# A change to a kernel

A Trainium2 kernel in Tile for eight cores. Each change is traced through the code before it is run; then its result is given, and at the end why.

## The reference

~~~python
import numpy as np
import jax
import jax.numpy as jnp
def _softmax(x, axis=-1):
    return jax.nn.softmax(x, axis=axis)
def _gelu(x):
    return jax.nn.gelu(x, approximate=True)
def _silu(x):
    return jax.nn.silu(x)
def _sigmoid(x):
    return jax.nn.sigmoid(x)
def _layernorm(x, axis=-1, eps=1e-5):
    m = jnp.mean(x, axis=axis, keepdims=True)
    v = jnp.var(x, axis=axis, keepdims=True)
    return (x - m) / jnp.sqrt(v + eps)
def _scatter_add(tgt, idx, src, axis=0):
    return tgt.at[idx].add(src)
def _segment_sum(src, seg, n):
    return jax.ops.segment_sum(src, seg, n)
kernel_name = 'mk_adj_preln_d2_adj_512_a20f2c'
def setup_float32(seed: int = 0):
    np.random.seed(seed)
    _w = jnp.asarray
    def _rec_inputs():
        import jax
        import jax.numpy as jnp
        _gk = jax.random.key(0)
        x = -0.0002928 + 1 * jax.random.normal(jax.random.fold_in(_gk, 1), (4096, 512), jnp.float32)
        _a = jax.random.bernoulli(jax.random.fold_in(_gk, 2), 0.00390625, (4096, 4096))
        _a = jnp.logical_or(_a, jnp.swapaxes(_a, -1, -2))
        _a = jnp.logical_or(_a, jnp.eye(4096, dtype=bool))
        _af = _a.astype(jnp.float32)
        _af = _af * jax.random.uniform(jax.random.fold_in(_gk, 3), (4096, 4096), jnp.float32, 0.05, 1)
        adj = _af
        return x, adj
    x, adj = _rec_inputs()
    def _L0_gnn_setup():
        import jax, jax.numpy as jnp
        import numpy as np
        N = 8192
        D = 512
        key = jax.random.key(0)
        k_h, k_a, k_q, k_k, k_v = jax.random.split(key, 5)
        H = jax.random.normal(k_h, (N, D), dtype=jnp.float32)
        A = jax.random.uniform(k_a, (N, N), dtype=jnp.float32)
        W_Q = jax.random.uniform(k_q, (D, D), dtype=jnp.float32)
        W_K = jax.random.uniform(k_k, (D, D), dtype=jnp.float32)
        W_V = jax.random.uniform(k_v, (D, D), dtype=jnp.float32)
        return {'H': H, 'A': A, 'W_Q': W_Q, 'W_K': W_K, 'W_V': W_V}
    _L0_gnn_all = _L0_gnn_setup()
    _L0_gnn_in = {k: v for k, v in _L0_gnn_all.items() if k in ('W_Q', 'W_K', 'W_V', )}
    del _L0_gnn_all
    def _L1_gnn_setup():
        import jax, jax.numpy as jnp
        import numpy as np
        N, DIN, F, H = (4096, 512, 64, 8)
        EPS = float(np.finfo(np.float64).eps)
        key = jax.random.key(0)
        ks = jax.random.split(key, 6)
        scale_k = (6.0 / (DIN + F)) ** 0.5
        scale_a = (6.0 / (F + 1)) ** 0.5
        return {'x': jax.random.normal(ks[0], (N, DIN), jnp.float32), 'adj': jax.random.normal(ks[1], (N, N), jnp.float32), 'kernels': jax.random.uniform(ks[2], (H, DIN, F), jnp.float32, -scale_k, scale_k), 'attn_self': jax.random.uniform(ks[3], (H, F), jnp.float32, -scale_a, scale_a), 'attn_neigh': jax.random.uniform(ks[4], (H, F), jnp.float32, -scale_a, scale_a), 'biases': jnp.zeros((H, F), jnp.float32)}
    _L1_gnn_all = _L1_gnn_setup()
    _L1_gnn_in = {k: v for k, v in _L1_gnn_all.items() if k in ('kernels', 'attn_self', 'attn_neigh', 'biases', )}
    del _L1_gnn_all
    return {
        "x": x,
        "adj": adj,
        "L0_gnn_W_Q": _L0_gnn_in["W_Q"],
        "L0_gnn_W_K": _L0_gnn_in["W_K"],
        "L0_gnn_W_V": _L0_gnn_in["W_V"],
        "L1_gnn_kernels": _L1_gnn_in["kernels"],
        "L1_gnn_attn_self": _L1_gnn_in["attn_self"],
        "L1_gnn_attn_neigh": _L1_gnn_in["attn_neigh"],
        "L1_gnn_biases": _L1_gnn_in["biases"],
    }
def reference_float32(x, adj, L0_gnn_W_Q, L0_gnn_W_K, L0_gnn_W_V, L1_gnn_kernels, L1_gnn_attn_self, L1_gnn_attn_neigh, L1_gnn_biases):
    import jax
    import jax.numpy as jnp
    def _L0_gnn_ref(H, A, W_Q, W_K, W_V):
        import jax, jax.numpy as jnp
        import numpy as np
        N = 8192
        D = 512
        scale = 1.0 / jnp.sqrt(jnp.asarray(H.shape[1], dtype=H.dtype))
        HQ = H @ W_Q
        HK = H @ W_K
        scores = jnp.einsum('nd,md->nm', HQ, HK)
        scores = scores * A * scale
        attn = jax.nn.softmax(scores, axis=1)
        return attn @ (H @ W_V)
    def _L1_gnn_ref(x, adj, kernels, attn_self, attn_neigh, biases):
        import jax, jax.numpy as jnp
        import numpy as np
        N, DIN, F, H = (4096, 512, 64, 8)
        EPS = float(np.finfo(np.float64).eps)
        mask = (adj > 0).astype(x.dtype)
        outs = []
        for h in range(kernels.shape[0]):
            feats = x @ kernels[h]
            a_s = feats @ attn_self[h]
            a_n = feats @ attn_neigh[h]
            diff = a_s[:, None] - a_n[None, :]
            dense = jnp.exp(-(diff * diff)) * mask
            dense = dense / (dense.sum(axis=1, keepdims=True) + EPS)
            outs.append(dense @ feats + biases[h])
        out = jnp.concatenate(outs, axis=-1)
        return jax.nn.relu(out)
    h = jnp.maximum(_layernorm(x, axis=-1), 0.0)
    x = x + _L0_gnn_ref(h, adj, L0_gnn_W_Q, L0_gnn_W_K, L0_gnn_W_V)
    h = jnp.maximum(_layernorm(x, axis=-1), 0.0)
    x = x + _L1_gnn_ref(h, adj, L1_gnn_kernels, L1_gnn_attn_self, L1_gnn_attn_neigh, L1_gnn_biases)
    return x
_drawn_inputs = setup_float32
def setup_float32(seed=0):
    import zlib
    import numpy as np
    out = dict(_drawn_inputs(seed))
    spreads = {'L1_gnn_biases': (0.0, 0.8)}
    factors = {'L0_gnn_W_Q': 8.0,
     'L0_gnn_W_K': 7.871,
     'L1_gnn_kernels': 8.0,
     'L1_gnn_attn_self': 8.0,
     'L1_gnn_attn_neigh': 8.0}
    for name, (base, spread) in spreads.items():
        noise = np.random.default_rng([zlib.crc32(name.encode()), seed]).standard_normal(out[name].shape)
        drawn = base * np.exp(spread * noise) if base else spread * noise
        out[name] = jnp.asarray(drawn.astype(out[name].dtype))
    for name, factor in factors.items():
        out[name] = (out[name] * factor).astype(out[name].dtype)
    return out
def setup_inputs():
    return {k: jnp.asarray(v).astype(jnp.bfloat16) for k, v in setup_float32(0).items()}
def reference(**inputs):
    out = reference_float32(**{k: v.astype(jnp.float32) for k, v in inputs.items()})
    return jax.tree.map(lambda v: v.astype(jnp.bfloat16), out)
~~~

## The kernel

This version passes the check below.

~~~python
import math
import concourse.bass as bass
import concourse.tile as tile
from concourse import mybir
from concourse.masks import make_identity
F32 = mybir.dt.float32
BF = mybir.dt.bfloat16
I16 = mybir.dt.int16
AF = mybir.ActivationFunctionType
OP = mybir.AluOpType
AX = mybir.AxisListType
PSUM = bass.MemoryType.PSUM
N, D, H, F = 4096, 512, 8, 64
R = 512
NT = 4
MT = 32
W65 = F + 1
FE = H * W65
PW = FE + 128
GROUPS = [list(range(8))]
LN_EPS = 1e-5
EPS = float(2.0**-52)
C_ERF = 4.0 / math.sqrt(math.pi)
def input_shard_spec():
    return {"x": (("core_a", "core_b", "hbm"), None), "adj": (("core_a", "core_b", "hbm"), None)}
def kernel(tc, ins, outs):
    nc = tc.nc
    x, adj = ins["x"], ins["adj"]
    wq, wk, wv = ins["L0_gnn_W_Q"], ins["L0_gnn_W_K"], ins["L0_gnn_W_V"]
    kern, a_self, a_neigh, bias = (
        ins["L1_gnn_kernels"], ins["L1_gnn_attn_self"], ins["L1_gnn_attn_neigh"], ins["L1_gnn_biases"],
    )
    out = outs[0]
    GATHER = "R p f -> S p R f"
    ENG = {mybir.EngineType.PE, mybir.EngineType.Activation, mybir.EngineType.DVE}
    PB = 8 * PW * 2
    HB = 24 * 1024
    EB = HB + 32 * 1024
    NB = EB + 16 * 1024
    GB = NB + 32 * 1024
    MB = GB + 4096
    BANK = 2048
    EH = 4
    with (
        tc.tile_pool(name="keep", bufs=1) as keep,
        tc.tile_pool(name="keep_a", bufs=1) as keep_a,
        tc.tile_pool(name="wk0", bufs=2) as wk0,
        tc.tile_pool(name="ps", bufs=1, space=PSUM) as ps,
    ):
        order = tc.manual_schedule(engines=ENG)
        order.__enter__()
        xl = [keep.tile([128, D], BF, name=f"xl{t}") for t in range(NT)]
        for t in range(NT):
            (nc.sync, nc.scalar)[t % 2].dma_start(out=xl[t][:], in_=x[t * 128:(t + 1) * 128, :])
        identb = keep.tile([128, 128], BF, name="identb")
        identf = keep.tile([128, 128], F32, name="identf")
        eps_t = keep.tile([128, 2], F32, name="eps_t")
        mhalf = keep.tile([128, 2], F32, name="mhalf")
        nc.vector.memset(eps_t[:], LN_EPS)
        nc.vector.memset(mhalf[:], -0.5)
        zeros = keep_a.tile([128, 512], BF, name="zeros", offset=MB + 8192)
        nc.vector.memset(zeros[:], 0.0)
        make_identity(nc, identf[:])
        nc.vector.tensor_copy(identb[:], identf[:])
        wq_s = keep_a.tile([128, 4, D], BF, name="wq_s", offset=0)
        wk_s = keep_a.tile([128, 4, D], BF, name="wk_s", offset=4096)
        wkT = keep_a.tile([128, 4, D], BF, name="wkT", offset=8192)
        hqT = keep_a.tile([128, 4, R], BF, name="hqT", offset=12288)
        hTl = keep_a.tile([128, 4, 4, 128], BF, name="hTl", offset=16384)
        hl = keep_a.tile([128, 4, D], BF, name="hl", offset=20480)
        hTp = [keep_a.tile([128, 8, 4, 128], BF, name=f"hTp{c}", offset=HB + c * 8192) for c in range(NT)]
        hnp = [keep_a.tile([128, 8, D], BF, name=f"hnp{c}", offset=NB + c * 8192) for c in range(NT)]
        gT = keep_a.tile([128, 4, R], BF, name="gT", offset=GB)
        x2 = keep.tile([128, NT, D], F32, name="x2")
        pays = [keep.tile([128, PW], BF, name=f"pay{t}") for t in range(NT)]
        biasb = keep.tile([128, H * F], BF, name="biasb")
        idx = keep.tile([128, 1], F32, name="idx")
        idn = keep.tile([128, 1], F32, name="idn")
        hidx = keep.tile([128, H], F32, name="hidx")
        selS = keep.tile([128, H], F32, name="selS")
        selN = keep.tile([128, H], F32, name="selN")
        cS = keep.tile([128, 1], F32, name="cS")
        cN = keep.tile([128, 1], F32, name="cN")
        split = keep.tile([96, R], BF, name="split")
        kcat = keep.tile([128, 4, H, F], BF, name="kcat")
        w96 = keep.tile([128, 4, 96], F32, name="w96")
        wv_s = keep.tile([128, 4, D], BF, name="wv_s")
        def ln_scalars(*batches):
            outs_ = []
            for srcs in batches:
                n = len(srcs)
                st = wk0.tile([128, n, 6], F32, name="st")
                mv = wk0.tile([128, n, 2], F32, name="mv")
                rs = wk0.tile([128, n], F32, name="rs")
                ve = wk0.tile([128, n], F32, name="ve")
                nm = wk0.tile([128, n], F32, name="nm")
                for i, src in enumerate(srcs):
                    nc.vector.bn_stats(st[:, i, :], src)
                    nc.vector.bn_aggr(mv[:, i, :], st[:, i, :])
                nc.gpsimd.tensor_tensor(ve[:], mv[:, :, 1], eps_t[:, 0:n], op=OP.add)
                nc.gpsimd.tensor_tensor(rs[:], ve[:], mhalf[:, 0:n], op=OP.pow)
                if n == 1:
                    nc.gpsimd.tensor_scalar(nm[:], mv[:, :, 0], rs[:, 0:1], -1.0, op0=OP.mult, op1=OP.mult)
                outs_.append((n, mv, rs, nm))
            for n, mv, rs, nm in outs_:
                if n > 1:
                    nc.vector.scalar_tensor_tensor(nm[:], mv[:, :, 0], -1.0, rs[:], op0=OP.mult, op1=OP.mult)
            return [(rs[:, i:i + 1], nm[:, i:i + 1]) for n, mv, rs, nm in outs_ for i in range(n)]
        def weave(order, **gens):
            for ch in order.replace(" ", ""):
                if ch == "c":
                    with tc.high_priority():
                        next(gens[ch], None)
                else:
                    next(gens[ch], None)
        def pt_tile():
            return ps.tile([128, 8, 128], BF, name="pt", bufs=2, offset=0)
        nc.sync.dma_start(out=wk_s[:], in_=wk[:, :].rearrange("(k p) d -> p k d", p=128))
        nc.sync.dma_start(out=wq_s[:], in_=wq[:, :].rearrange("(k p) d -> p k d", p=128))
        def load_adj(t):
            adjs.append(wk0.tile([128, N], BF, name="adjt", bufs=2))
            nc.sync.dma_start(out=adjs[t][:], in_=adj[t * 128:(t + 1) * 128, :])
        att = keep_a.tile([128, 2, H * F], BF, name="att", offset=MB)
        adjs = [wk0.tile([128, N], BF, name="adjt", bufs=2)]
        nc.sync.dma_start(out=adjs[0][:], in_=adj[0:128, :])
        def wk_tr(d):
            pt = pt_tile()
            for i in range(4):
                nc.tensor.transpose(pt[:, i, :], wk_s[:, i, d * 128:(d + 1) * 128], identb[:])
            nc.scalar.copy(wkT[:, d, :], pt[:, 0:4, :].rearrange("p a b -> p (a b)"))
        for k in range(4):
            nc.sync.dma_start(
                out=kcat[:, k, :, :], in_=kern[:, k * 128:(k + 1) * 128, :].rearrange("h p f -> p h f"))
        for i, a in enumerate((a_self, a_neigh)):
            nc.sync.dma_start(
                out=att[:, i, :], in_=a[:, :].flatten().unsqueeze(0).to_broadcast([128, H * F]))
        def warm(n):
            pw = ps.tile([128, 512], F32, name="warm", offset=7 * BANK)
            for _ in range(n):
                nc.tensor.matmul(pw[:], zeros[:, 0:128], zeros[:], start=True, stop=True)
        warm(13)
        lns = ln_scalars([xl[0][:], xl[1][:]], [xl[2][:], xl[3][:]])
        for t in range(NT):
            rs, nm = lns[t]
            nc.scalar.activation(hl[:, t, :], xl[t][:], AF.Relu, bias=nm, scale=rs)
        for t in range(NT):
            pt = pt_tile()
            for k in range(4):
                nc.tensor.transpose(pt[:, k, :], hl[:, t, k * 128:(k + 1) * 128], identb[:])
            nc.vector.tensor_copy(hTl[:, t, :, :], pt[:, 0:4, :])
            warm(1)
        with tc.collective(
            replica_groups=GROUPS, shared_outs=[a[:] for a in (*hTp, *hnp)], sems=8) as cc:
            for c in range(NT):
                cc.remote_dma_broadcast_einops(
                    hTp[c][:].rearrange("p r k n -> p r (k n)"), hTl[:, c, :, :].rearrange("p k n -> p (k n)"),
                    remote_sem=cc.sems[c], repeat=GATHER)
            for c in range(NT):
                cc.remote_dma_broadcast_einops(hnp[c][:], hl[:, c, :], remote_sem=cc.sems[4 + c], repeat=GATHER)
            for c in range(NT):
                cc.wait_inc(cc.sems[c], 16, acquire=[hTp[c][:]])
            for c in range(NT):
                cc.wait_inc(cc.sems[4 + c], 16, acquire=[hnp[c][:]])
        def prep():
            nc.gpsimd.iota(
                idx[:], pattern=[[0, 1]], base=0, channel_multiplier=1, allow_small_or_imprecise_dtypes=True)
            nc.gpsimd.iota(
                hidx[:], pattern=[[1, H]], base=0, channel_multiplier=0, allow_small_or_imprecise_dtypes=True)
            for b in (32, 64):
                nc.vector.tensor_scalar(idx[b:b + 32, :], idx[b:b + 32, :], float(-b), None, op0=OP.add)
            nc.vector.tensor_scalar(idn[:], idx[:], -8.0, None, op0=OP.add)
            nc.vector.tensor_scalar(selS[:], hidx[:], idx[:, 0:1], None, op0=OP.is_equal)
            nc.vector.tensor_scalar(selN[:], hidx[:], idn[:, 0:1], None, op0=OP.is_equal)
            nc.vector.tensor_reduce(cS[:], selS[:], axis=AX.X, op=OP.add)
            nc.vector.tensor_reduce(cN[:], selN[:], axis=AX.X, op=OP.add, negate=True)
            nc.gpsimd.memset(w96[:], 0.0)
            yield
            for k in range(4):
                for i in range(2):
                    pr = keep_a.tile([128, H, F], F32, name="pr", offset=MB + 2048, bufs=2)
                    nc.gpsimd.tensor_tensor(
                        pr[:], kcat[:, k, :, :], att[:, i, :].rearrange("p (h f) -> p h f", f=F), op=OP.mult)
                    nc.vector.tensor_reduce(w96[:, k, i * 8:i * 8 + 8], pr[:], axis=AX.X, op=OP.add)
                nc.gpsimd.tensor_copy(w96[:, k, 32:48], w96[:, k, 0:16])
                nc.gpsimd.tensor_copy(w96[:, k, 64:80], w96[:, k, 0:16])
                yield
            for t in range(NT):
                nc.gpsimd.memset(pays[t][:, 0:FE], 1.0)
                nc.gpsimd.memset(pays[t][:, FE:], 0.0)
        def proj(w, src, dst, between=None):
            for d in range(4):
                pu = ps.tile([128, R], F32, name="pu", bufs=2, offset=2 * BANK)
                for k in range(4):
                    nc.tensor.matmul(pu[:], w[:, k, d * 128:(d + 1) * 128], src(k), start=k == 0, stop=k == 3)
                if d % 2 == 0:
                    nc.vector.tensor_copy(dst[:, d, :], pu[:])
                else:
                    last = nc.scalar.copy(dst[:, d, :], pu[:])
                if between is not None:
                    between(d)
            return last
        pg = prep()
        next(pg)
        gate = proj(wq_s, lambda k: hTl[:, :, k, :], hqT, wk_tr)
        with tc.issue_after(gate.ins):
            adjs.append(wk0.tile([128, N], BF, name="adjt", bufs=2))
            nc.scalar.dma_start(out=adjs[1][:], in_=adj[128:256, :])
            nc.scalar.dma_start(out=wv_s[:], in_=wv[:, :].rearrange("(k p) d -> p k d", p=128))
            nc.scalar.dma_start(
                out=biasb[:], in_=bias[:, :].flatten().unsqueeze(0).to_broadcast([128, H * F]))
        proj(wkT, lambda k: hqT[:, k, :], gT)
        maskT = keep_a.tile([128, MT, R], BF, name="maskT", offset=MB)
        def masks(t):
            av = adjs[t][:].rearrange("p (r q) -> p r q", r=8)
            lo, hi = av[:, 0:4, :], av[:, 4:8, :]
            nc.vector.tensor_scalar(lo, lo, 0.0, None, op0=OP.is_gt)
            nc.vector.tensor_scalar(hi, hi, 0.0, 16.0, op0=OP.is_gt, op1=OP.mult)
            yield
            nc.vector.tensor_tensor(lo, lo, hi, op=OP.add)
            yield
            nc.vector.tensor_scalar(av[:, 2:4, :], av[:, 2:4, :], 4.0, None, op0=OP.mult)
            nc.vector.tensor_tensor(av[:, 0:2, :], av[:, 0:2, :], av[:, 2:4, :], op=OP.add)
            nc.vector.tensor_scalar(av[:, 1, :], av[:, 1, :], 2.0, None, op0=OP.mult)
            nc.vector.tensor_tensor(av[:, 0, :], av[:, 0, :], av[:, 1, :], op=OP.add)
            yield
            pt = pt_tile()
            for c in range(4):
                nc.tensor.transpose(pt[:, c, :], av[:, 0, c * 128:(c + 1) * 128], identb[:])
            packed = wk0.tile([128, 4, 128], I16, name="packed", bufs=1)
            nc.vector.tensor_copy(packed[:], pt[:, 0:4, :])
            yield
            mv = maskT[:].bitcast(I16).rearrange("p (c r) n -> p r c n", r=8)
            for r in range(8):
                nc.vector.tensor_scalar(
                    mv[:, r, :, t * 128:(t + 1) * 128], packed[:], 14 - r, 0x4000,
                    op0=OP.logical_shift_left, op1=OP.bitwise_and)
                if r in (3, 7):
                    yield
        scale = 1.0 / math.sqrt(D)
        st_ = {}
        def scores(t):
            sas = []
            mx = wk0.tile([128, 4], F32, name="mx")
            nmx = wk0.tile([128, 1], F32, name="nmx")
            sm = wk0.tile([128, 4], F32, name="sm")
            av = adjs[t][:].rearrange("p (r c n) -> p c r n", r=8, c=NT)
            st_[t] = (sas, nmx, sm, [])
            for c in range(4):
                pss = ps.tile([128, 8, 128], F32, name="pss", bufs=2, offset=4 * BANK)
                for hh in range(2):
                    for k in range(4):
                        nc.tensor.matmul(
                            pss[:, hh * 4:(hh + 1) * 4, :], gT[:, k, t * 128:(t + 1) * 128],
                            hTp[c][:, hh * 4:(hh + 1) * 4, k, :], start=k == 0, stop=k == 3)
                sa = keep_a.tile([128, 8, 128], F32, name="sa", bufs=4, offset=EB)
                sas.append(sa)
                nc.vector.tensor_tensor_reduce(
                    sa[:], pss[:], av[:, c, :, :], scale, -3.0e38, OP.mult, OP.max, mx[:, c:c + 1])
                if c == 3:
                    nc.vector.tensor_reduce(nmx[:], mx[:], axis=AX.X, op=OP.max, negate=True)
                yield
        def exp(t, c):
            sas, nmx, sm, p = st_[t]
            pc = wk0.tile([128, 8, 128], BF, name="p", bufs=4)
            p.append(pc)
            nc.scalar.activation(
                pc[:], sas[c][:], AF.Exp, bias=nmx[:, 0:1], scale=1.0, accum_out=sm[:, c:c + 1])
        def attend(t, nxt):
            p = st_[t][3]
            pu = ps.tile([128, D], F32, name="pU", offset=3 * BANK)
            st_[t] += (pu,)
            pTs = []
            def tr(c):
                pt = pt_tile()
                for r in range(8):
                    nc.tensor.transpose(pt[:, r, :], p[c][:, r, :], identb[:])
                pT = wk0.tile([128, 8, 128], BF, name="pT", bufs=3)
                nc.scalar.copy(pT[:], pt[:])
                pTs.append(pT)
            def mm(c):
                for r in range(8):
                    nc.tensor.matmul(
                        pu[:], pTs[c][:, r, :], hnp[c][:, r, :], start=c + r == 0, stop=c == 3 and r == 7)
            for c in range(5):
                if c < 4:
                    tr(c)
                    yield
                    if nxt is not None and c > 0:
                        exp(nxt, c - 1)
                if c > 0:
                    mm(c - 1)
                    yield
            if nxt is not None:
                exp(nxt, 3)
        def chain(t):
            sm, pu = st_[t][2], st_[t][4]
            rsm = wk0.tile([128, 1], F32, name="rsm")
            nc.vector.tensor_reduce(rsm[:], sm[:], axis=AX.X, op=OP.add)
            nc.vector.reciprocal(rsm[:], rsm[:])
            u = keep_a.tile([128, D], BF, name="u", offset=20736)
            nc.vector.tensor_scalar(u[:], pu[:], rsm[:, 0:1], None, op0=OP.mult)
            yield
            pt = pt_tile()
            for k in range(4):
                nc.tensor.transpose(pt[:, k, :], u[:, k * 128:(k + 1) * 128], identb[:])
            uT = keep_a.tile([128, 4, 128], BF, name="uT", offset=21760)
            nc.scalar.copy(uT[:], pt[:, 0:4, :])
            yield
            po = ps.tile([128, D], F32, name="po", offset=2 * BANK)
            for k in range(4):
                nc.tensor.matmul(po[:], uT[:, k, :], wv_s[:, k, :], start=k == 0, stop=k == 3)
            nc.vector.tensor_tensor(x2[:, t, :], po[:], xl[t][:], op=OP.add)
            ((rs, nm),) = ln_scalars([x2[:, t, :]])
            yield
            h2 = wk0.tile([128, D], F32, name="h2", bufs=1)
            nc.scalar.activation(h2[:], x2[:, t, :], AF.Relu, bias=nm, scale=rs)
            yield
            ptf = ps.tile([128, 4, 128], F32, name="ptf", offset=2 * BANK)
            for k in range(4):
                nc.tensor.transpose(ptf[:, k, :], h2[:, k * 128:(k + 1) * 128], identf[:])
            h2Tf = wk0.tile([128, 4, 128], F32, name="h2Tf", bufs=1)
            h2Tb = keep_a.tile([128, 4, 128], BF, name="h2Tb", offset=22784)
            nc.vector.tensor_copy(h2Tf[:], ptf[:])
            nc.scalar.copy(h2Tb[:], h2Tf[:])
            yield
            pa = ps.tile([96, 128], F32, name="pt", bufs=2, offset=0)
            for k in range(4):
                nc.tensor.matmul(pa[:], w96[:, k, :], h2Tf[:, k, :], start=k == 0, stop=k == 3)
            pf = ps.tile([128, D], F32, name="pf", offset=2 * BANK)
            for k in range(4):
                nc.tensor.matmul(
                    pf[:], h2Tb[:, k, :], kcat[:, k, :, :].rearrange("p h f -> p (h f)"),
                    start=k == 0, stop=k == 3)
            nc.scalar.copy(
                pays[t][:, 0:FE].rearrange("p (h w) -> p h w", w=W65)[:, :, 0:F],
                pf[:].rearrange("p (h f) -> p h f", f=F))
            sl = slice(t * 128, (t + 1) * 128)
            sp = split[:, sl]
            r1 = wk0.tile([96, 128], F32, name="r1", bufs=1)
            mid = wk0.tile([96, 128], BF, name="mid", bufs=1)
            nc.vector.tensor_copy(sp, pa[:])
            nc.vector.tensor_tensor(r1[:], pa[:], sp, op=OP.subtract)
            nc.vector.tensor_copy(mid[:], r1[:])
            nc.vector.tensor_copy(split[32:64, sl], mid[32:64, :])
            nc.vector.tensor_tensor(split[64:96, sl], r1[64:96, :], mid[64:96, :], op=OP.subtract)
            nc.vector.tensor_scalar(
                pays[t][0:96, FE:], sp, cN[0:96, 0:1], cS[0:96, 0:1], op0=OP.mult, op1=OP.add)
            yield
        pieces = [((0, 1), 0, 4), ((2, 3), 0, 4), ((4, 5), 0, 4), ((6,), 0, 4), ((7,), 0, 3), ((7,), 3, 1)]
        full = [(g, min(3, MT - g), 0, NT) for g in range(0, MT, 3)]
        late = [(0, 12, 3, 1), (12, 12, 3, 1), (24, 3, 0, NT), (27, 3, 0, NT), (30, 2, 0, NT)]
        first = [(g, 4, 0, 2) for g in range(0, 16, 4)]
        second = [(0, 8, 2, 1), (8, 8, 2, 1)] + [(g, 2, 0, 3) for g in range(16, 24, 2)]
        early = [
            [(h, *g) for h in (0, 1) for g in first] + [(h, *g) for h in range(2, EH) for g in first],
            [(h, *g) for h in range(2, EH) for g in second] + [(h, *g) for h in (0, 1) for g in second],
        ]
        accs, rsels = {}, {}
        stage, pend, fresh, nz = [], [], set(), [0]
        def rsel_for(h, lo, hi):
            if h not in rsels:
                rsels[h] = keep_a.tile([96, R], BF, name="rsel", bufs=4, offset=EB + 12288)
            nc.vector.tensor_scalar(
                rsels[h][:, lo:hi], split[:, lo:hi], selS[0:96, h:h + 1], selN[0:96, h:h + 1],
                op0=OP.mult, op1=OP.add)
        def group_z(h, j0, n, t0, nt, one_bank, last):
            w = nt * 128
            e = keep_a.tile([128, 3 * R], BF, name="e", bufs=3, offset=HB + 2 * PB)
            ev = e[:, 0:n * w].rearrange("p (n w) -> p n w", w=w)
            if one_bank:
                sub = 512 // w
                for i in range(0, n, sub):
                    k = min(sub, n - i)
                    z = ps.tile([128, 512], F32, name="ze", bufs=3, offset=4 * BANK)
                    for q in range(k):
                        j = j0 + i + q
                        nc.tensor.matmul(
                            z[:, q * w:(q + 1) * w], payall[j // 8][0:96, j % 8, FE:],
                            rsels[h][:, t0 * 128:t0 * 128 + w], start=True, stop=True)
                    nc.scalar.activation(
                        e[:, i * w:(i + k) * w], z[:, 0:k * w], AF.Derivative_Erf)
            else:
                z = ps.tile([128, 3 * 512], F32, name=f"z{nz[0] % 2}", offset=(4 * BANK, 0)[nz[0] % 2])
                nz[0] += 1
                zv = z[:, 0:n * w].rearrange("p (n w) -> p n w", w=w)
                zs = [z[:, i * w:(i + 1) * w] for i in range(n)]
                for i in range(n):
                    j = j0 + i
                    nc.tensor.matmul(
                        zs[i], payall[j // 8][0:96, j % 8, FE:], rsels[h][:, t0 * 128:t0 * 128 + w],
                        start=True, stop=True)
                nc.scalar.activation(ev, zv, AF.Derivative_Erf)
            stage.append((h, j0, n, t0, nt, ev, last))
        def group_mask():
            h, j0, n, t0, nt, ev, last = stage.pop(0)
            w = nt * 128
            m = keep_a.tile([128, 3 * R], BF, name="m", bufs=4, offset=EB)
            mv = m[:, 0:n * w].rearrange("p (n w) -> p n w", w=w)
            nc.vector.tensor_tensor(mv, ev, maskT[:, j0:j0 + n, t0 * 128:t0 * 128 + w], op=OP.mult)
            pend.append((h, j0, n, t0, nt, mv, last))
        def acc_of(h, t):
            if h < 2:
                bank, n, slot = (7, 6, h * 3 + t) if t < 3 else (3, 2, h)
            elif h < EH and not part:
                bank, n, slot = 3, 6, (h - 2) * 3 + t
            else:
                bank, n, slot = (3, 7)[h % 2], NT, t
            if bank not in accs:
                accs[bank] = ps.tile([128, n, W65], F32, name=f"acc{bank}", offset=bank * BANK)
                fresh.add(bank)
            return bank, accs[bank], slot
        def group_main():
            h, j0, n, t0, nt, mv, last = pend.pop(0)
            for i in range(n):
                j = j0 + i
                for q in range(nt):
                    bank, acc, slot = acc_of(h, t0 + q)
                    nc.tensor.matmul(
                        acc[:, slot, :], mv[:, i, q * 128:(q + 1) * 128],
                        payall[j // 8][:, j % 8, h * W65:(h + 1) * W65],
                        start=bank in fresh, stop=last is not None and i == n - 1, skip_group_check=True)
                    fresh.discard(bank)
            return None if last is None else (h, last)
        def flush(keep_n):
            while len(stage) > min(1, keep_n):
                group_mask()
            while len(pend) > max(keep_n - 1, 0):
                done = group_main()
                if done is not None:
                    fin.append(finish(*done))
            for f in list(fin):
                if next(f, 1) or keep_n == 0:
                    for _ in f:
                        pass
                    fin.remove(f)
        def finish(h, i):
            heads, p0, pn = pieces[i]
            pe = p0 + pn
            hs = slice(h * F, (h + 1) * F)
            if h < 2:
                segs = [(accs[7][:, h * 3:h * 3 + 3, :], 0, 3), (accs[3][:, h:h + 1, :], 3, 1)]
                if h == 1:
                    accs.clear()
            else:
                bank = (3, 7)[h % 2]
                acc = accs[bank]
                if pe == NT:
                    accs.pop(bank)
                segs = [(acc[:, p0:pe, :], p0, pn)]
            rush = h == 1 or h == H - 1
            if not rush:
                yield 0
            if 2 <= h < EH:
                total = keep_a.tile([128, NT, W65], F32, name="total", offset=22784)
                nc.vector.tensor_tensor(
                    total[:, 0:3, :], acc[:, 0:3, :], part[0][:, (h - 2) * 3:(h - 1) * 3, :], op=OP.add)
                nc.vector.tensor_copy(total[:, 3, :], acc[:, 3, :])
                segs = [(total[:], 0, NT)]
                yield 0
            den = wk0.tile([128, NT], F32, name="den")
            y = keep_a.tile([128, NT, F], F32, name="y", bufs=2, offset=20736)
            dst = mine[i][:, :, heads.index(h), :]
            for a, t, n in segs:
                nc.vector.tensor_scalar(den[:, t:t + n], a[:, :, F], EPS * C_ERF, None, op0=OP.add)
            nc.vector.reciprocal(den[:, p0:pe], den[:, p0:pe])
            if not rush:
                yield 0
            if pn == 1:
                nc.vector.scalar_tensor_tensor(
                    y[:, p0, :], acc[:, p0, 0:F], den[:, p0:pe], biasb[:, hs], op0=OP.mult, op1=OP.add)
            else:
                for a, t, n in segs:
                    nc.vector.tensor_tensor(
                        y[:, t:t + n, :], a[:, :, 0:F], den[:, t:t + n].unsqueeze(2).to_broadcast([128, n, F]),
                        op=OP.mult)
                if h < H - 1:
                    yield 0
                nc.vector.tensor_tensor(
                    y[:, p0:pe, :], y[:, p0:pe, :], biasb[:, hs].unsqueeze(1).to_broadcast([128, pn, F]), op=OP.add)
                if h < H - 1:
                    yield 0
            nc.vector.scalar_tensor_tensor(
                dst, y[:, p0:pe, :], 0.0, x2[:, p0:pe, hs], op0=OP.max, op1=OP.add)
            if h == heads[-1]:
                ship(i)
        s0, s1, s2, s3 = (scores(t) for t in range(4))
        m0, m1, m2, m3 = (masks(t) for t in range(4))
        a0, a1, a2, a3 = attend(0, 1), attend(1, 2), attend(2, 3), attend(3, None)
        c0, c1, c2, c3 = (chain(t) for t in range(4))
        weave("sspspsp", s=s0, p=pg)
        for c in range(4):
            exp(0, c)
        weave("sspmsmp", s=s1, m=m0, p=pg)
        weave("ttstmttm", t=a0, s=s1, m=m0)
        load_adj(2)
        weave("tmtmnttn", t=a0, m=m0, n=m1)
        order.__exit__(None, None, None)
        weave("cscscsttcs", s=s2, c=c0, t=a1)
        weave("tnctnt", t=a1, c=c0, n=m1)
        load_adj(3)
        weave("tncttntt", t=a1, c=c0, n=m1)
        weave("cscscsttcs", s=s3, c=c1, t=a2)
        payall = [
            keep_a.tile([128, 8, PW], BF, name=f"payall{t}", offset=(0, PB, HB, HB + PB)[t]) for t in range(NT)]
        with tc.collective(
            replica_groups=GROUPS, shared_outs=[a[:] for a in payall], sems=4) as cc:
            def send(t):
                cc.remote_dma_broadcast_einops(payall[t][:], pays[t][:], remote_sem=cc.sems[t], repeat=GATHER)
            def recv(t):
                cc.wait_inc(cc.sems[t], 16, acquire=[payall[t][:]])
            send(0)
            weave("tcmtmtcmtmtmtmtt", t=a2, c=c1, m=m2)
            dummy = wk0.tile([128, 1], F32, name="dummy")
            nc.scalar.activation(dummy[:], st_[3][2][:, 0:1], AF.Derivative_Erf)
            send(1)
            recv(0)
            recv(1)
            fin, part = [], []
            def early_groups():
                for lo, hi, groups in ((0, 256, early[0]), (256, 384, early[1])):
                    for h in range(EH):
                        rsel_for(h, lo, hi)
                    for g in groups:
                        group_z(*g, True, None)
                        flush(3)
                        if groups is early[1] and g[0] < 2 and not part and all(q[0] < 2 for q in stage + pend):
                            sums = keep.tile([128, 6, W65], F32, name="sums")
                            nc.vector.tensor_copy(sums[:], accs.pop(3)[:])
                            part.append(sums)
                        yield
            eg = early_groups()
            weave("cttneectneectnteeecteneeectteeeecee", t=a3, c=c2, n=m3, e=eg)
            send(2)
            recv(2)
            weave("cncnenceeeceeceec", c=c3, n=m3, e=eg)
            for _ in eg:
                pass
            for g in (s0, s1, s2, s3, c0, c1, c2, c3, a0, a1, a2, a3, m0, m1, m2, m3, pg):
                assert not list(g)
            order = tc.manual_schedule(engines=ENG)
            order.__enter__()
            send(3)
            recv(3)
        sizes = [1024 * pn * len(g) for g, p0, pn in pieces]
        every_at = [sum(sizes[:i]) for i in range(len(pieces))]
        every = [
            keep_a.tile([128, 8, pn * len(g) * F], BF, name=f"every{i}", offset=NB + every_at[i])
            for i, (g, p0, pn) in enumerate(pieces)]
        mine = [
            keep_a.tile([128, pn, len(g), F], BF, name=f"mine{i}", offset=GB + every_at[i] // 8)
            for i, (g, p0, pn) in enumerate(pieces)]
        with tc.collective(
            replica_groups=GROUPS, shared_outs=[a[:] for a in every], sems=len(pieces)) as cc:
            def ship(i):
                cc.remote_dma_broadcast_einops(
                    every[i][:], mine[i][:].rearrange("p t h f -> p (t h f)"), remote_sem=cc.sems[i], repeat=GATHER)
            for h in range(EH):
                rsel_for(h, 384, 512)
            work = [(0, g) for g in late[0:2]] + [(1, g) for g in late[0:2]]
            work += [(0, g) for g in late[2:]] + [(1, g) for g in late[2:]]
            work += [(h, g) for h in range(2, EH) for g in late]
            work += [(h, g) for h in range(EH, H - 1) for g in full]
            work += [(H - 1, (g, n, 0, 2)) for g, n in ((0, 6), (6, 6), (12, 5), (17, 5), (22, 5), (27, 5))]
            work += [(H - 1, (g, n, 2, 1)) for g, n in ((0, 11), (11, 11), (22, 10))]
            work += [(H - 1, (g, n, 3, 1)) for g, n in ((0, 11), (11, 11), (22, 6), (28, 4))]
            for q, (h, g) in enumerate(work):
                if g[0] == 24 and EH - 2 < h < H - 1 and h + 1 not in rsels:
                    rsel_for(h + 1, 0, R)
                last = None
                if g[0] + g[1] == MT:
                    last = next((
                        i for i, (heads, p0, pn) in enumerate(pieces)
                        if h in heads and p0 + pn == g[2] + g[3]), None)
                group_z(h, *g, False, last)
                flush(2 if (h, g[2]) == (H - 1, 3) else 3)
            flush(0)
            for i, (g, p0, pn) in enumerate(pieces):
                cc.wait_inc(cc.sems[i], 16, acquire=[every[i][:]])
                cols = out[:, g[0] * F:(g[-1] + 1) * F].rearrange("(r t p) d -> p r t d", r=8, p=128)
                src = every[i][:].rearrange("p r (t d) -> p r t d", t=pn)
                if pn == NT:
                    nc.sync.dma_start(
                        out=cols.rearrange("p r t d -> p (r t) d"), in_=src.rearrange("p r t d -> p (r t) d"))
                else:
                    for q in range(pn):
                        nc.sync.dma_start(out=cols[:, :, p0 + q, :], in_=src[:, :, q, :])
        order.__exit__(None, None, None)
~~~

## The check

Each version is built for the chip and then run in the instruction-level simulator with its race detector on. The run must end, and the outputs must be finite and agree with the reference within bounds. A version can fail by a data race, a semaphore race, a deadlock, NaN or inf, wrong values, a read of memory that it has not written, or a refusal by the build. The simulator fills memory that was never written with NaN and refuses most reads of bytes that still belong to an earlier tile. Tile gives a tile its slot at its first write; tiles of one tag take their slots in the order in which the code first writes them, while other ready work may be reordered; a deadlock over slots is found when the kernel is built.

## Change 1, to the kernel above

~~~diff
--- before.py
+++ after.py
@@ -69,7 +69,7 @@
         hTl = keep_a.tile([128, 4, 4, 128], BF, name="hTl", offset=16384)
         hl = keep_a.tile([128, 4, D], BF, name="hl", offset=20480)
         hTp = [keep_a.tile([128, 8, 4, 128], BF, name=f"hTp{c}", offset=HB + c * 8192) for c in range(NT)]
-        hnp = [keep_a.tile([128, 8, D], BF, name=f"hnp{c}", offset=NB + c * 8192) for c in range(NT)]
+        hvp = [keep_a.tile([128, 8, D], BF, name=f"hvp{c}", offset=NB + c * 8192) for c in range(NT)]
         gT = keep_a.tile([128, 4, R], BF, name="gT", offset=GB)
         x2 = keep.tile([128, NT, D], F32, name="x2")
         pays = [keep.tile([128, PW], BF, name=f"pay{t}") for t in range(NT)]
@@ -120,6 +120,7 @@
         def load_adj(t):
             adjs.append(wk0.tile([128, N], BF, name="adjt", bufs=2))
             nc.sync.dma_start(out=adjs[t][:], in_=adj[t * 128:(t + 1) * 128, :])
+        nc.sync.dma_start(out=wv_s[:], in_=wv[:, :].rearrange("(k p) d -> p k d", p=128))
         att = keep_a.tile([128, 2, H * F], BF, name="att", offset=MB)
         adjs = [wk0.tile([128, N], BF, name="adjt", bufs=2)]
         nc.sync.dma_start(out=adjs[0][:], in_=adj[0:128, :])
@@ -149,18 +150,15 @@
                 nc.tensor.transpose(pt[:, k, :], hl[:, t, k * 128:(k + 1) * 128], identb[:])
             nc.vector.tensor_copy(hTl[:, t, :, :], pt[:, 0:4, :])
             warm(1)
-        with tc.collective(
-            replica_groups=GROUPS, shared_outs=[a[:] for a in (*hTp, *hnp)], sems=8) as cc:
-            for c in range(NT):
-                cc.remote_dma_broadcast_einops(
-                    hTp[c][:].rearrange("p r k n -> p r (k n)"), hTl[:, c, :, :].rearrange("p k n -> p (k n)"),
-                    remote_sem=cc.sems[c], repeat=GATHER)
-            for c in range(NT):
-                cc.remote_dma_broadcast_einops(hnp[c][:], hl[:, c, :], remote_sem=cc.sems[4 + c], repeat=GATHER)
-            for c in range(NT):
-                cc.wait_inc(cc.sems[c], 16, acquire=[hTp[c][:]])
-            for c in range(NT):
-                cc.wait_inc(cc.sems[4 + c], 16, acquire=[hnp[c][:]])
+        gather_cm = tc.collective(
+            replica_groups=GROUPS, shared_outs=[a[:] for a in (*hTp, *hvp)], sems=8)
+        gather = gather_cm.__enter__()
+        for c in range(NT):
+            gather.remote_dma_broadcast_einops(
+                hTp[c][:].rearrange("p r k n -> p r (k n)"), hTl[:, c, :, :].rearrange("p k n -> p (k n)"),
+                remote_sem=gather.sems[c], repeat=GATHER)
+        for c in range(NT):
+            gather.wait_inc(gather.sems[c], 16, acquire=[hTp[c][:]])
         def prep():
             nc.gpsimd.iota(
                 idx[:], pattern=[[0, 1]], base=0, channel_multiplier=1, allow_small_or_imprecise_dtypes=True)
@@ -205,7 +203,6 @@
         with tc.issue_after(gate.ins):
             adjs.append(wk0.tile([128, N], BF, name="adjt", bufs=2))
             nc.scalar.dma_start(out=adjs[1][:], in_=adj[128:256, :])
-            nc.scalar.dma_start(out=wv_s[:], in_=wv[:, :].rearrange("(k p) d -> p k d", p=128))
             nc.scalar.dma_start(
                 out=biasb[:], in_=bias[:, :].flatten().unsqueeze(0).to_broadcast([128, H * F]))
         proj(wkT, lambda k: hqT[:, k, :], gT)
@@ -280,7 +277,7 @@
             def mm(c):
                 for r in range(8):
                     nc.tensor.matmul(
-                        pu[:], pTs[c][:, r, :], hnp[c][:, r, :], start=c + r == 0, stop=c == 3 and r == 7)
+                        pu[:], pTs[c][:, r, :], hvp[c][:, r, :], start=c + r == 0, stop=c == 3 and r == 7)
             for c in range(5):
                 if c < 4:
                     tr(c)
@@ -297,19 +294,8 @@
             rsm = wk0.tile([128, 1], F32, name="rsm")
             nc.vector.tensor_reduce(rsm[:], sm[:], axis=AX.X, op=OP.add)
             nc.vector.reciprocal(rsm[:], rsm[:])
-            u = keep_a.tile([128, D], BF, name="u", offset=20736)
-            nc.vector.tensor_scalar(u[:], pu[:], rsm[:, 0:1], None, op0=OP.mult)
-            yield
-            pt = pt_tile()
-            for k in range(4):
-                nc.tensor.transpose(pt[:, k, :], u[:, k * 128:(k + 1) * 128], identb[:])
-            uT = keep_a.tile([128, 4, 128], BF, name="uT", offset=21760)
-            nc.scalar.copy(uT[:], pt[:, 0:4, :])
-            yield
-            po = ps.tile([128, D], F32, name="po", offset=2 * BANK)
-            for k in range(4):
-                nc.tensor.matmul(po[:], uT[:, k, :], wv_s[:, k, :], start=k == 0, stop=k == 3)
-            nc.vector.tensor_tensor(x2[:, t, :], po[:], xl[t][:], op=OP.add)
+            nc.vector.scalar_tensor_tensor(
+                x2[:, t, :], pu[:], rsm[:, 0:1], xl[t][:], op0=OP.mult, op1=OP.add)
             ((rs, nm),) = ln_scalars([x2[:, t, :]])
             yield
             h2 = wk0.tile([128, D], F32, name="h2", bufs=1)
@@ -487,7 +473,20 @@
         m0, m1, m2, m3 = (masks(t) for t in range(4))
         a0, a1, a2, a3 = attend(0, 1), attend(1, 2), attend(2, 3), attend(3, None)
         c0, c1, c2, c3 = (chain(t) for t in range(4))
-        weave("sspspsp", s=s0, p=pg)
+        hvl = keep_a.tile([128, 4, D], BF, name="hvl", offset=20480)
+        def values():
+            for t in range(NT):
+                pu = ps.tile([128, D], F32, name="pu", bufs=2, offset=2 * BANK)
+                for k in range(4):
+                    nc.tensor.matmul(pu[:], hTl[:, t, k, :], wv_s[:, k, :], start=k == 0, stop=k == 3)
+                nc.scalar.copy(hvl[:, t, :], pu[:])
+                gather.remote_dma_broadcast_einops(
+                    hvp[t][:], hvl[:, t, :], remote_sem=gather.sems[4 + t], repeat=GATHER)
+                yield
+        weave("vsvspvspvsp", s=s0, p=pg, v=(vg := values()))
+        for c in range(NT):
+            gather.wait_inc(gather.sems[4 + c], 16, acquire=[hvp[c][:]])
+        gather_cm.__exit__(None, None, None)
         for c in range(4):
             exp(0, c)
         weave("sspmsmp", s=s1, m=m0, p=pg)
@@ -495,11 +494,11 @@
         load_adj(2)
         weave("tmtmnttn", t=a0, m=m0, n=m1)
         order.__exit__(None, None, None)
-        weave("cscscsttcs", s=s2, c=c0, t=a1)
+        weave("csscstts", s=s2, c=c0, t=a1)
         weave("tnctnt", t=a1, c=c0, n=m1)
         load_adj(3)
         weave("tncttntt", t=a1, c=c0, n=m1)
-        weave("cscscsttcs", s=s3, c=c1, t=a2)
+        weave("csscstts", s=s3, c=c1, t=a2)
         payall = [
             keep_a.tile([128, 8, PW], BF, name=f"payall{t}", offset=(0, PB, HB, HB + PB)[t]) for t in range(NT)]
         with tc.collective(
@@ -529,10 +528,10 @@
                             part.append(sums)
                         yield
             eg = early_groups()
-            weave("cttneectneectnteeecteneeectteeeecee", t=a3, c=c2, n=m3, e=eg)
+            weave("cttneetneectnteeecteneeecttee", t=a3, c=c2, n=m3, e=eg)
             send(2)
             recv(2)
-            weave("cncnenceeeceeceec", c=c3, n=m3, e=eg)
+            weave("cneneeceeceec", c=c3, n=m3, e=eg)
             for _ in eg:
                 pass
             for g in (s0, s1, s2, s3, c0, c1, c2, c3, a0, a1, a2, a3, m0, m1, m2, m3, pg):
~~~

### Trace

1. The diff, hunk by hunk.
 - `hnp` becomes `hvp`: four [128, 8, 512] BF tiles at NB, same bytes.
 - `wv_s` is loaded early on `nc.sync`.
 - The gather is opened by hand with 8 semaphores. The four `hTp` sends and waits stay; the four value sends and waits leave.
 - The later `wv_s` load on `nc.scalar` goes.
 - `mm` reads `hvp`.
 - `chain` loses `u`, `uT`, `po` and two yields, and gains one `scalar_tensor_tensor` into `x2`.
 - `hvl` (offset 20480) and `values()` (PSUM tag `pu`) arrive, with four sends on `sems[4 + t]`, four waits and the exit.
 - Four weave strings lose letters.

2. Does `values()` form the right product? `hTl[:, t, k, :]` is the 128x128 transpose of feature block k of row tile t, stationary; `wv_s[:, k, :]` is [128, 512], moving. For t=0, k=0..3 accumulate into one [128, 512] F32 bank, giving h Wv for 128 rows. Trips t=1 and t=3 differ only in t. `wv_s` is written under that name by the early `nc.sync` load, which Tile orders before the first matmul. Four `v` letters execute four bodies, each up to its yield. `hvp[t][p, r, :]` then holds the value rows of core r, tile t, matching `pTs[c][:, r, :]`. Algebraically attn(h Wv) is what the reference computes, so indexing closes.

3. Memory for `hvl`: 4 * 512 * 2 = 4096 bytes, 20480 to 24576, which equals HB. It takes the bytes of `hl`, whose last readers are now the PE transposes before `hTl`. Later `h2Tb` at 22784 and `payall1` (10368 to 20736) overlap `hvl`; both come after its sends in code, and the tile release depends on all accessors. `hTl` ends at 20480 and is untouched before `payall`. `wv_s` stays in `keep`, so there is no growth there.

4. PSUM: `pu` in `values()` has the same tag, offset and 2 KiB shape as in `proj`, in banks 2 and 3, two slots. Each is evacuated by `nc.scalar.copy(hvl[:, t, :], pu[:])`; trip 2 waits for the copy of trip 0. `pU` in bank 3 is first written in `a0`, after those copies. `pt` uses banks 0 and 1, `pss` 4 to 7. The start flag at k=0 covers its own bank only. Closed.

5. Can the manual order cycle? PE order is v0, s(c=0), v1, s(c=1) and so on. s needs `hTp[c]`, which needs only peers' `hTl` sends, issued before any value send. v1 waits behind s(c=0), hence on hTp[0], but no core withholds its `hTp` send for a value. The value waits follow all four value sends. No cycle.

6. Semaphores: `sems[0..3]` each get one broadcast and one wait of 16; `sems[4..7]` likewise, after the weave. No semaphore is shared between two broadcasts. `a0`'s `mm` reads `hvp` after `acquire=[hvp[c][:]]` in code order.

7. The new `chain` instruction: `x2[:, t, :], pu[:], rsm[:, 0:1], xl[t][:]`. One tensor input is PSUM and one SBUF, and the pointer scalar is in SBUF. The Trainium skill allows VectorE at most one tensor input from PSUM, so it is legal.

8. Weave counts. `chain` now has 4 yields. c0: 2 in "csscstts", 1 in "tnctnt", 1 in "tncttntt". c1: 2 + 2. c2 in "cttneetneectnteeecteneeecttee": 4. c3 in "cneneeceeceec": 4. Mask 3 has 6 yields: n is 4 + 2. `a3` has 8 yields: t is 2+1+2+1+2. s2 and s3 have 4 each. So every `assert not list(g)` holds. Each fourth c precedes its `send`.

9. Early groups: the first string has 12 e, the second 7. `early[0]` has 16 groups, so the rsel write for columns 256 to 384 occurs at e number 17, after `recv(2)` and after c2 wrote `split`. `acc3` shares bank 3 with `pU` of tile 3: nine mains run by e 12, the ninth being h=2. It comes after the last `mm`, and waits for c3's read of `pU`. That read is on DVE at high priority, in a region without manual order, and needs no result of `acc3`. Closed.

10. Rounding. Formerly `hl` (values around 0.4 on average) was gathered in BF and multiplied by Wv into F32, so `po` reached `x2` without another 16-bit rounding. Now `hvl` is BF after Wv. Is that comparable? h is relu of a normal, mean 0.4; Wv is uniform on [0, 1), unscaled, mean 0.5. Each hv is about 512 * 0.4 * 0.5 = 102. In [64, 128) BF spacing is 0.5, so the error has rms 0.144. The scores are of order 1e7 times adj, so softmax is nearly one-hot and does not average the error away.

11. The old error for comparison: `hl` rounding is about 0.0008 per element. Through the varying part of Wv (std 0.289) over 512 terms this is about 0.005. When attention is one-hot, rounding `u` adds almost nothing. The new error is some 28 times larger in what layernorm keeps.

12. What does layernorm do with it? It subtracts the common 102. The remaining spread across columns is about sqrt(2.6² + 3.8² + 1) = 4.7. So h2 has error about 0.031 per element, against about 0.001 before.

13. Layer 1 amplifies this. Kernels are uniform within 0.816 (std 0.47), attention vectors within 2.43 (std 1.4). The combined weight in `w96` has std 0.47 * 1.4 * 8 = 5.3. Over about 256 active features the logit error is 16 * 0.031 * 5.3 = 2.6, against about 0.09 before. The weight is exp(-diff²), whose width is below 1. The three-way `split` and F32 `w96` exist to keep these logits exact, and they now carry an input already wrong by 2.6.

14. Effect on the output: a row has about 33 neighbours, the logit differences spread over about 100, so the nearest lies some 4 away and the next is a similar gap further. An error near 3.7 in the difference changes the dominant neighbour, or crosses the EPS cutoff near 6, in a large fraction of rows and heads. Each such entry changes by several units, as features have std about 7. The residual is near 100, so the relative output error is some percent. The bounds are not printed, so this could still be tolerated.

15. Weighing: no ordering, slot, count or legality fault was found; the riskiest new overlap, `hvl` on `hl`, closes in step 3. What remains is the BF rounding of `hvl` on values near 102, certain on every schedule, amplified by layernorm and the narrow Gaussian. The forecast is finite values that miss the bounds, with doubt only over how loose those bounds are.

Verdict before the run: it gives wrong values (chance of passing: 40 in 100).

### Result

The version gave wrong values.

~~~text
AssertionError: relative error 2.333238e-02 > 2e-2
assert 0.02333237561024171 < 0.02
~~~

## Trying a fix

Step 10 named this fault: 2.333238e-02 exceeds 2e-2 because `hvl` rounds values near 102 to 16 bits. A repair can remove their common part before rounding. Since softmax weights sum to one, one constant subtracted at `hvl` and added at `x2` is exact algebra.

~~~diff
--- before.py
+++ after.py
@@ -22,4 +22,5 @@
 EPS = float(2.0**-52)
 C_ERF = 4.0 / math.sqrt(math.pi)
+V_MID = 102.0
 def input_shard_spec():
     return {"x": (("core_a", "core_b", "hbm"), None), "adj": (("core_a", "core_b", "hbm"), None)}
@@ -297,4 +298,5 @@
             nc.vector.scalar_tensor_tensor(
                 x2[:, t, :], pu[:], rsm[:, 0:1], xl[t][:], op0=OP.mult, op1=OP.add)
+            nc.vector.tensor_scalar(x2[:, t, :], x2[:, t, :], V_MID, None, op0=OP.add)
             ((rs, nm),) = ln_scalars([x2[:, t, :]])
             yield
@@ -480,5 +482,5 @@
                 for k in range(4):
                     nc.tensor.matmul(pu[:], hTl[:, t, k, :], wv_s[:, k, :], start=k == 0, stop=k == 3)
-                nc.scalar.copy(hvl[:, t, :], pu[:])
+                nc.vector.tensor_scalar(hvl[:, t, :], pu[:], -V_MID, None, op0=OP.add)
                 gather.remote_dma_broadcast_einops(
                     hvp[t][:], hvl[:, t, :], remote_sem=gather.sems[4 + t], repeat=GATHER)
~~~

The centred values spread by about 5, so rounding costs near 0.008 each instead of 0.144, close to the old 0.005 from `hl`. The shift returns in F32 before `ln_scalars`. Moving the evacuation of `pu` to VectorE keeps code order, needs only `wv_s` and `hTl`, and adds no tile, semaphore or yield. What remains is how near the bound the original kernel already stood, which is not printed; a pass is likely. Chance of passing: 88 in 100.

The patched version passed the check.

The pass confirms that the 16-bit rounding of `hvl` put the error over the bound and that centring brings it under; the new error is not printed, and the patched version was not run on a chip. The patch cures the fault and keeps the early product. It gives up generality: `V_MID` of 102.0 suits these drawn weights, and other weights keep the algebra but may lose the accuracy.

## Why change 1 failed

The deciding rule is that the rounding error of a 16-bit tile scales with the stored magnitude, while a later layernorm removes a common part but not the error made in storing it. The dtypes in the code give the rule; the bound comes from the message.

Before the change the gathered `hl` held small numbers, and `po` went from F32 PSUM into F32 `x2`, so the large common part of that product met no BF store ahead of the layernorm. A BF tile on the chip has the same step, so the same loss is to be expected there; no chip run is shown.

The trace in hindsight. The forecast was right and for the real cause. Step 10 decided it; steps 11 to 14 carried the 0.144 through layernorm and `w96` to "some percent", and 2.33e-2 fits that.

Step 9 is false in one count: "the first string has 12 e"; it has 13, so with 7 in the second there are 20. Its conclusion stands: e number 17 is the fourth of the second string, after `recv(2)`.

Step 14's nearest-neighbour gap of 4 was an estimate, and it left the unprinted bound open; the message settles that at 2e-2. The patched version adds one constant, puts a VectorE add in place of the ScalarE copy of `pu`, and adds one VectorE instruction on `x2` in `chain`. It passes with the same sends, waits, weaves and yields, so it also supports the closures of steps 2, 3, 5, 6, 7 and 8 in the simulator, and that of step 4 with `pu` read by VectorE instead of ScalarE.

To carry over. When a change moves a BF store to a point where the values carry a large common part, as after a multiplication by unscaled positive weights, compare the BF step at the new magnitude with the spread that a following layernorm keeps, then follow that error through the next weights.
